# A change to a kernel

A Trainium2 kernel in raw Bass. Each change is traced through the code before it is run; then its result is given, and at the end why.

## The inputs

From the reference program:

~~~python
kernel_name = 'mk_vit_tower_d1_tok_img256_r4_06f017'
~~~

The reference program's inputs, by name, type and shape:

~~~text
x: float32 [32, 3, 64, 64]
L0_tok_W: float32 [64, 768]
L0_tok_b: float32 [64]
L0_attn_ln_g: float32 [64]
L0_attn_ln_b: float32 [64]
L0_attn_w_qkv: float32 [64, 768]
L0_attn_w_out: float32 [256, 64]
L0_attn_b_out: float32 [64]
L0_attn_res_kernel: float32 [8, 1, 33, 1]
L0_ffn_Wg: float32 [64, 8]
L0_ffn_bg: float32 [8]
L0_ffn_W1: float32 [8, 64, 128]
L0_ffn_b1: float32 [8, 128]
L0_ffn_W2: float32 [8, 128, 64]
L0_ffn_b2: float32 [8, 64]
~~~

## The kernel

This version passes the check below. Parts that the changes do not touch are left out, as marked.

~~~python
from contextlib import ExitStack
import numpy as np
import concourse.bass as bass
# ... lines 4 to 9 stand in the diff
IMAGES = 32
TOKENS = 16
PADS = 112
ROWS = TOKENS + 1
PER_TILE = 7
TILES = -(-IMAGES // PER_TILE)
D = 64
HEADS = 8
DH = 32
CHUNKS = 6
EXPERTS = 8
HIDDEN = 128
ITERS = 6
EPS = 1e-5
BLOCKS = [min(PER_TILE, IMAGES - PER_TILE * t) for t in range(TILES)]
R = [ROWS * n for n in BLOCKS]
OFF = [ROWS * PER_TILE * t for t in range(TILES)]
# ... lines 27 to 32 stand in the diff
P119 = dict(tokb=D, bout=D, toep=C)
CST = dict(ident=128, blocks=RMAX, wcol=ROWS, wsym=ROWS, eye=ROWS, selw=PER_TILE, winv=ROWS,
           before=EXPERTS * EXPERTS, farl=RMAX, farr=2 * RMAX)
def starts(widths):
    out, at = {}, 0
    for name, w in widths.items():
        out[name] = (at, at + w)
        at += w
    return out, at
def vit_layer(nc, x_in, p128_in, p65_in, p119_in, b2_in, cst_in, out):
    with ExitStack() as ctx:
        def sb(name, shape, dt=F32):
            return ctx.enter_context(nc.sbuf_tensor(name, shape, dt))
        def sem(name):
            return ctx.enter_context(nc.semaphore(name))
# ... lines 48 to 55 left out
        b2 = sb("b2", [EXPERTS, D])
# ... lines 57 to 63 left out
        def const(name, rows=128):
            return cst[0:rows, colc[name][0]:colc[name][1]]
# ... lines 66 to 68 left out
        w2 = v128("w2").rearrange("p (e d) -> p e d", e=EXPERTS)
        wqk = v65("wqk").rearrange("p (c m) -> p c m", c=4)
        wg = v65("wg", D + 1)
        w1 = v65("w1", D + 1).rearrange("p (e h) -> p e h", e=EXPERTS)
        toep = v119("toep").rearrange("p (h c) -> p h c", h=HEADS)
        ident = const("ident")
        h = sb("h", [RMAX, TILES, D])
        base = sb("base", [RMAX, TILES, D])
# ... lines 77 to 95 left out
        colw = sb("colw", [PER_TILE, 3, HEADS, ROWS])
        peak = sb("peak", [RMAX, 2])
        peak2 = sb("peak2", [2, 1])
        peakd = sb("peakd", [2, 2])
# ... lines 100 to 113 stand in the diff
        zT = sb("zT", [D + 1, TILES, RMAX])
        gate = sb("gate", [RMAX, EXPERTS])
        over = sb("over", [RMAX, EXPERTS, EXPERTS])
        tied = sb("tied", [RMAX, EXPERTS, EXPERTS])
        rank = sb("rank", [RMAX, EXPERTS])
# ... lines 119 to 125 stand in the diff
        def bank(b, rows, cols):
            return ps[0:rows, b, 0:cols]
        B_EMB, B_XT, B_QK, B_V, B_SCORE = 0, 1, 2, 3, 4
        def B_GRAM(t): return 0 if t < 3 else 1
        def B_COLS(t): return 2 if t < 3 else 3
        def B_AT(n): return 4 + n % 3
        B_TOEP, B_WVO, B_PEAK = 7, 7, 7
        def B_ITER(t): return 2 + t
        B_YV, B_ATT, B_FFN, B_MISC, B_UP, B_PICK = 0, 1, 2, 3, 4, 6
        def at3(t): return (t if t < 3 else t - 3) * C
        x_in_sem = [sem(f"x_loaded{t}") for t in range(TILES)]
        tokw_loaded, p128_loaded, p65_loaded = sem("tokw_loaded"), sem("p128_loaded"), sem("p65_loaded")
        p119_loaded, cst_loaded, b2_loaded = sem("p119_loaded"), sem("cst_loaded"), sem("b2_loaded")
        stored = sem("stored")
        wvo_done, emb_done, xt_done, qk_done, v_done = (sem(n) for n in (
            "wvo_done", "emb_done", "xt_done", "qk_done", "v_done"))
        score_done, cols_done, gram_done, at_done = (sem(n) for n in (
            "score_done", "cols_done", "gram_done", "at_done"))
        toep_done, peakT_done, peakb_done = sem("toep_done"), sem("peakT_done"), sem("peakb_done")
        x2_done, prod_done = sem("x2_done"), sem("prod_done")
        yv_done, att_done, zt_done, gate_done = (sem(n) for n in ("yv_done", "att_done", "zt_done", "gate_done"))
        up_done, pickT_done, pickb_done, ffn_done = (sem(n) for n in (
            "up_done", "pickT_done", "pickb_done", "ffn_done"))
        dve_step = sem("dve_step")
        setup_done = sem("setup_done")
        emb_read, arg_ready, xc_ready = sem("emb_read"), sem("arg_ready"), sem("xc_ready")
# ... lines 152 to 165 stand in the diff
        def x_tile(t, c):
            at = CHUNKS * OFF[t] + c * R[t]
            return x_sb[:, at:at + R[t]]
        def blocks(t, ap):
            return ap[:, :, None, :].broadcast_to([R[t], ap.shape[1], BLOCKS[t], ROWS])
# ... lines 171 to 179 stand in the diff
            sp.dma_start(p128[:, 0:CHUNKS * D], p128_in[:, 0:CHUNKS * D]).then_inc(tokw_loaded, 16)
            for t in range(TILES):
                cols = slice(CHUNKS * OFF[t], CHUNKS * (OFF[t] + R[t]))
                sp.dma_start(x_sb[:, cols], x_in[:, cols]).then_inc(x_in_sem[t], 16)
            for t in range(TILES):
                sp.wait_ge(res_ready, t + 1)
                sp.dma_start(out[OFF[t]:OFF[t] + R[t], :], res[0:R[t], t, :]).then_inc(stored, 16)
            sp.wait_ge(stored, 16 * TILES)
        @block.gpsimd
# ... lines 189 to 199 stand in the diff
                pool.wait_ge(arg_ready, 2 * (t + 1))
                nc.gpsimd.tensor_tensor(rstd[r, t, :], powarg[r, t, :], exponent[r, :],
                                        ALU.pow).then_inc(rstd_ready, 1)
            for t in range(TILES):
                r = slice(0, R[t])
                pool.wait_ge(xc_ready, 2 * (t + 1))
                nc.gpsimd.tensor_tensor(base[r, t, :], h[r, t, :], v119("bout")[r, :],
                                        ALU.add).then_inc(base_step, 1)
# ... lines 208 to 213 stand in the diff
                nc.gpsimd.tensor_tensor(rstd[r, t, 0:1], powarg[r, t, 0:1], exponent[r, 0:1],
                                        ALU.pow).then_inc(rstd2_ready, 1)
        @block.scalar
        def _(act):
# ... lines 218 to 221 left out
            act.dma_start(b2[:, :], b2_in).then_inc(b2_loaded, 16)
            act.wait_ge(wvo_done, 1)
            nc.scalar.copy(wvo[:, :], bank(B_WVO, D, HEADS * D)).then_inc(wvo_ready, 1)
# ... lines 225 to 232 stand in the diff
                    r = slice(0, R[t])
                    act.wait_ge(xt_done, t + 1)
                    cols = slice(OFF[t], OFF[t] + R[t])
                    nc.scalar.activation(
                        xnT[:, cols].rearrange("p (n s) -> p n s", s=ROWS)[:, :, 1:ROWS],
                        bank(B_XT, D, R[t]).rearrange("p (n s) -> p n s", s=ROWS)[:, :, 1:ROWS],
                        ACT.Identity, bias=ln[:, 1:2], scale=ln[:, 0:1]).then_inc(xnT_ready, 1)
# ... lines 240 to 242 left out
                    nc.scalar.activation(qk[:, t % 2, 0:2, 0:R[t]],
                                         bank(B_QK, 128, 2 * R[t]).rearrange("p (c n) -> p c n", c=2),
                                         ACT.Copy, scale=DH ** -0.5).then_inc(q_ready, 1)
                    nc.scalar.activation(qk[:, t % 2, 2:4, 0:R[t]],
                                         ps[:, B_QK, 2 * R[t]:4 * R[t]].rearrange("p (c n) -> p c n", c=2),
                                         ACT.Copy).then_inc(q_ready, 1)
                    act.wait_ge(v_done, t + 1)
# ... lines 250 to 283 stand in the diff
                        act.wait_ge(up_done, 2 * t + half + 1)
                        if t >= 2 and half == 0:
                            act.wait_ge(hidm_ready, 2 * (t - 1))
                        nc.scalar.activation(hid[:, t % 2, 4 * half:4 * half + 4, 0:R[t]],
                                             bank(B_UP + half, HIDDEN, 4 * R[t]).rearrange(
                                                 "p (e n) -> p e n", e=4),
                                             ACT.Gelu).then_inc(hid_ready, 1)
                if s < TILES:
                    act.wait_ge(zt_done, s + 1)
                    nc.scalar.copy(zT[0:D, s, 0:R[s]], bank(B_MISC, D, R[s])).then_inc(zT_ready, 1)
        @block.vector
        def _(dve):
            steps = [0]
            def own(instruction):
                steps[0] += 1
                instruction.then_inc(dve_step, 1)
                dve.wait_ge(dve_step, steps[0])
            tt, ts, stt = nc.vector.tensor_tensor, nc.vector.tensor_scalar, nc.vector.scalar_tensor_tensor
            dve.wait_ge(cst_loaded, 16)
# ... lines 303 to 311 stand in the diff
                r = slice(0, R[t])
                own(nc.vector.bn_stats(stats[r, t, :], src))
                own(nc.vector.bn_aggr(moments[r, t, :], stats[r, t, :]))
            def embed(t):
                r = slice(0, R[t])
                dve.wait_ge(emb_done, t + 1)
                tt(h[r, t, :], bank(B_EMB, R[t], D), v119("tokb")[r, :], ALU.add).then_inc(emb_read, 1)
                dve.wait_ge(emb_read, t + 1)
                layernorm_stats(t, h[r, t, :])
                ts(powarg[r, t, 0:1], moments[r, t, 1:2], EPS, None, ALU.add).then_inc(arg_ready, 1)
                ts(powarg[r, t, 1:2], moments[r, t, 1:2], 1.0 + EPS, EPS * EPS, ALU.mult, ALU.add
                   ).then_inc(arg_ready, 1)
            def normalise(t):
                r = slice(0, R[t])
                dve.wait_ge(rstd_ready, t + 1)
                ts(xc[r, t, :], h[r, t, :], moments[r, t, 0:1], rstd[r, t, 1:2], ALU.subtract, ALU.mult
                   ).then_inc(xc_ready, 1)
                ts(h2[r, t, :], h[r, t, :], moments[r, t, 0:1], rstd[r, t, 0:1], ALU.subtract, ALU.mult
                   ).then_inc(xc_ready, 1)
            def scores_out(t):
                r = slice(0, R[t])
# ... lines 333 to 335 left out
                for j in range(4):
                    dve.wait_ge(score_done, 4 * t + j + 1)
                    nc.vector.tensor_reduce(
                        score[r, p, j:HEADS:4, :],
                        bank(B_SCORE + j, R[t], 2 * R[t]).rearrange("p (a g c) -> p a c g", a=2, c=ROWS),
# ... lines 341 to 343 left out
                tt(score[r, p], score[r, p], smax[r, p, :, None].broadcast_to([R[t], HEADS, ROWS]),
                   ALU.subtract).then_inc(score_ready, 1)
            def softmax(t):
                r = slice(0, R[t])
                p = t % 2
                wcol = const("wcol", R[t])[:, None, :].broadcast_to([R[t], HEADS, ROWS])
                wsym = const("wsym", R[t])[:, None, :].broadcast_to([R[t], HEADS, ROWS])
                dve.wait_ge(e_ready, t + 1)
                own(tt(e[r, p], e[r, p], wcol, ALU.mult))
                own(nc.vector.tensor_reduce(z[r, p, :], e[r, p], AX, ALU.add))
                own(nc.vector.reciprocal(rz[r, p, :], z[r, p, :]))
                own(tt(e[r, p], e[r, p], rz[r, p, :, None].broadcast_to([R[t], HEADS, ROWS]), ALU.mult))
# ... lines 356 to 364 stand in the diff
                if 1 <= t <= TILES:
                    normalise(t - 1)
                if t >= 2:
                    scores_out(t - 2)
                if t >= 2:
                    if t == 2:
                        dve.wait_ge(pool_setup, 7)
                    softmax(t - 2)
            def column_peaks(tiles, rows, count):
                dve.wait_ge(cols_done, count)
                n = len(tiles)
                t0 = tiles[0]
                own(tt(colw[0:rows, 0:n].rearrange("p t h c -> p (t h) c"),
                       ps[0:rows, B_COLS(t0), at3(t0):at3(t0) + n * C].rearrange("p (h c) -> p h c", c=ROWS),
                       const("winv", rows)[:, None, :].broadcast_to([rows, n * HEADS, ROWS]), ALU.mult))
# ... lines 380 to 382 left out
            dve.wait_ge(a_ready, 2 * TILES)
            column_peaks([0, 1, 2], PER_TILE, 3)
            column_peaks([3], PER_TILE, TILES)
            column_peaks([4], BLOCKS[4], TILES)
            nc.vector.tensor_reduce(peak[:, :], peaks[:, :, :], AX, ALU.max).then_inc(peak_ready, 1)
            dve.wait_ge(peakT_done, 1)
            own(nc.vector.tensor_reduce(peak2[:, :], bank(B_PEAK, 2, RMAX), AX, ALU.max))
            ts(peakd[:, :], ident[0:2, 0:2], peak2[:, 0:1], None, ALU.mult).then_inc(peakd_ready, 1)
# ... lines 391 to 435 stand in the diff
                tt(h2[r, t, :], base[r, t, :], bank(B_ATT, R[t], D), ALU.add).then_inc(h2_read, 1)
                dve.wait_ge(h2_read, t + 1)
                layernorm_stats(t, h2[r, t, :])
                ts(powarg[r, t, 0:1], moments[r, t, 1:2], EPS, None, ALU.add).then_inc(arg2_ready, 1)
                dve.wait_ge(rstd2_ready, t + 1)
                ts(zn[r, t, :], h2[r, t, :], moments[r, t, 0:1], rstd[r, t, 0:1], ALU.subtract, ALU.mult
                   ).then_inc(zn_ready, 1)
            def choose(t):
                r = slice(0, R[t])
                shape = [R[t], EXPERTS, EXPERTS]
                dve.wait_ge(gate_done, t + 1)
                nc.vector.tensor_copy(gate[r, :], bank(B_MISC, R[t], EXPERTS)).then_inc(gate_read, 1)
                dve.wait_ge(gate_read, t + 1)
                other = gate[r, None, :].broadcast_to(shape)
                mine = gate[r, :, None].broadcast_to(shape)
                own(tt(tied[r], other, mine, ALU.is_equal))
                own(tt(over[r], other, mine, ALU.is_gt))
                own(tt(tied[r], tied[r], const("before", R[t]).rearrange("p (e j) -> p e j", e=EXPERTS), ALU.mult))
                own(tt(over[r], over[r], tied[r], ALU.add))
                own(nc.vector.tensor_reduce(rank[r, :], over[r], AX, ALU.add))
                ts(pick[r, t, :], rank[r, :], 2.0, None, ALU.is_lt).then_inc(pick_ready, 1)
            def pick_out(t):
# ... lines 458 to 461 left out
                src = bank(B_MISC, EXPERTS, R[t])
                nc.vector.tensor_copy(pickT[:, p, 0:R[t]], src).then_inc(pickT_ready, 1)
                nc.vector.tensor_copy(pickTb[:, p, 0:R[t]], src).then_inc(pickT_ready, 1)
            def pick_hidden(t, half):
                p = t % 2
                dve.wait_ge(pickb_done, 2 * t + half + 1)
                dve.wait_ge(hid_ready, 2 * t + half + 1)
                tt(hidm[:, p, 4 * half:4 * half + 4, 0:R[t]], hid[:, p, 4 * half:4 * half + 4, 0:R[t]],
                   bank(B_PICK + half, HIDDEN, 4 * R[t]).rearrange("p (e n) -> p e n", e=4), ALU.mult
                   ).then_inc(hidm_ready, 1)
            def result(t):
                r = slice(0, R[t])
# ... lines 474 to 479 stand in the diff
                    attention_out(s)
                if s >= 1:
                    pick_out(s - 1)
                    pick_hidden(s - 1, 0)
                    pick_hidden(s - 1, 1)
                    result(s - 1)
# ... lines 486 to 491 stand in the diff
                          start=True, stop=True)
            last.then_inc(wvo_done, 1)
            def embed(t):
# ... lines 495 to 499 left out
                for c in range(CHUNKS):
                    last = mm(bank(B_EMB, R[t], D), x_tile(t, c), tokw[:, c, :],
                              start=(c == 0), stop=(c == CHUNKS - 1))
                last.then_inc(emb_done, 1)
            def turn(t):
# ... lines 505 to 509 left out
                nc.tensor.transpose(bank(B_XT, D, R[t]), xc[0:R[t], t, :], ident[0:R[t], 0:R[t]]
                                    ).then_inc(xt_done, 1)
            def project(t):
                cols = xnT[:, OFF[t]:OFF[t] + R[t]]
# ... lines 514 to 520 stand in the diff
                    last = mm(ps[:, B_QK, c * R[t]:(c + 1) * R[t]], wqk[:, c, :], cols, start=True, stop=True)
                last.then_inc(qk_done, 1)
                if t == 0:
                    pe.wait_ge(wvo_ready, 1)
                if t >= 1:
                    pe.wait_ge(v_ready, t)
                mm(bank(B_V, R[t], HEADS * D), cols, wvo[:, :], start=True, stop=True).then_inc(v_done, 1)
            def scores(t):
                p = t % 2
                pe.wait_ge(q_ready, 2 * (t + 1))
                if t == 0:
                    pe.wait_ge(setup_done, 2)
                    pe.wait_ge(wvo_ready, 1)
                for j in range(4):
                    if t >= 1:
                        pe.wait_ge(score_read, 4 * (t - 1) + j + 1)
                    g = slice(32 * j, 32 * j + 1 + BLOCKS[t])
                    q = slice(32 * j, 32 * j + 32)
                    mm(bank(B_SCORE + j, R[t], 2 * R[t]).rearrange("p (a n) -> p a n", a=2),
                       farl[g, 0:R[t]], farr[g, :, 0:R[t]], start=True, stop=False, skip_group_check=True)
                    for half in range(2):
                        last = mm(ps[0:R[t], B_SCORE + j, half * R[t]:(half + 1) * R[t]],
                                  qk[q, p, half, 0:R[t]], qk[q, p, 2 + half, 0:R[t]],
                                  start=False, stop=True, skip_group_check=True)
                    last.then_inc(score_done, 1)
            def gram(t):
                r = slice(0, R[t])
                pe.wait_ge(a_ready, 2 * t + 1)
                mm(ps[0:BLOCKS[t], B_COLS(t), at3(t):at3(t) + C], const("selw", R[t])[:, 0:BLOCKS[t]],
                   a[r, t].rearrange("p h c -> p (h c)"), start=True, stop=True).then_inc(cols_done, 1)
# ... lines 551 to 567 stand in the diff
                    embed(s)
                if 1 <= s <= TILES:
                    turn(s - 1)
# ... lines 571 to 577 left out
            pe.wait_ge(v_ready, TILES)
# ... lines 579 to 585 left out
            nc.tensor.transpose(bank(B_PEAK, 2, RMAX), peak[:, :], ident[0:RMAX, 0:RMAX]
                                ).then_inc(peakT_done, 1)
            pe.wait_ge(peakd_ready, 1)
            mm(bank(B_PEAK, RMAX, 2), ones2[:, :], peakd[:, :], start=True, stop=True).then_inc(peakb_done, 1)
            pe.wait_ge(at_ready, 2 * TILES)
# ... lines 591 to 633 stand in the diff
                if t >= 1:
                    pe.wait_ge(pickT_ready, 2 * t)
                nc.tensor.transpose(bank(B_MISC, D, R[t]), zn[0:R[t], t, :], ident[0:R[t], 0:R[t]]
                                    ).then_inc(zt_done, 1)
            def gates(t):
                pe.wait_ge(zT_ready, t + 1)
                mm(bank(B_MISC, R[t], EXPERTS), zT[:, t, 0:R[t]], wg, start=True, stop=True
                   ).then_inc(gate_done, 1)
            def up(t):
                for half in range(2):
                    if t >= 1:
                        pe.wait_ge(hid_ready, 2 * (t - 1) + half + 1)
                    for k in range(4):
                        last = mm(ps[:, B_UP + half, k * R[t]:(k + 1) * R[t]], w1[:, 4 * half + k, :],
                                  zT[:, t, 0:R[t]], start=True, stop=True)
                    last.then_inc(up_done, 1)
            def picks(t):
                pe.wait_ge(pick_ready, t + 1)
                nc.tensor.transpose(bank(B_MISC, EXPERTS, R[t]), pick[0:R[t], t, :], ident[0:R[t], 0:R[t]]
                                    ).then_inc(pickT_done, 1)
                pe.wait_ge(pickT_ready, 2 * (t + 1))
                for half in range(2):
# ... lines 656 to 662 stand in the diff
                if t == 0:
                    pe.wait_ge(b2_loaded, 16)
                if t >= 1:
                    pe.wait_ge(res_ready, t)
                mm(bank(B_FFN, R[t], D), pickT[:, t % 2, 0:R[t]], b2[:, :], start=True, stop=False)
                for k in range(EXPERTS):
                    if k % 4 == 0:
                        pe.wait_ge(hidm_ready, 2 * t + k // 4 + 1)
                    last = mm(bank(B_FFN, R[t], D), hidm[:, t % 2, k, 0:R[t]], w2[:, k, :],
                              start=False, stop=(k == EXPERTS - 1))
                last.then_inc(ffn_done, 1)
# ... lines 674 to 686 left out
def shape_constants():
    row = np.arange(RMAX)
    image, place = row // ROWS, row % ROWS
    w = np.where(place == 0, np.sqrt(PADS), 1.0)
    wc = np.where(np.arange(ROWS) == 0, np.sqrt(PADS), 1.0)
    parts = {}
    parts["ident"] = np.eye(128)
# ... lines 694 to 700 stand in the diff
    farl, farr = np.zeros((128, RMAX)), np.zeros((128, 2, RMAX))
    for j in range(4):
        farl[32 * j] = -FAR
# ... lines 704 to 707 left out
    parts["farl"], parts["farr"] = farl, farr.reshape(128, -1)
    cols, n = starts(CST)
    out = np.zeros((128, n), np.float32)
    for name, (lo, hi) in cols.items():
        out[:len(parts[name]), lo:hi] = parts[name]
    return out
def pack(rows, widths, parts):
    cols, n = starts(widths)
    out = np.zeros((rows, n), np.float32)
    for name, (lo, hi) in cols.items():
        out[:len(parts[name]), lo:hi] = parts[name]
    return out
def kernel(x, L0_tok_W, L0_tok_b, L0_attn_ln_g, L0_attn_ln_b, L0_attn_w_qkv, L0_attn_w_out, L0_attn_b_out,
# ... lines 721 to 723 left out
    x, W, tok_b, g, b, w_qkv, w_out, b_out, rk, Wg, bg, W1, b1, W2, b2 = (np.asarray(i) for i in (
# ... lines 725 to 727 left out
    rows = np.zeros((CHUNKS, 128, IMAGES, ROWS), np.float32)
    rows[..., 1:] = patches
    rows = rows.reshape(CHUNKS, 128, ALL_ROWS).transpose(1, 0, 2)
    x_l = np.concatenate([rows[:, :, OFF[t]:OFF[t] + R[t]].reshape(128, -1) for t in range(TILES)], axis=1)
    wout_bd = np.zeros((2, 4, DH, 4, D), np.float32)
    for j in range(4):
        wout_bd[:, j, :, j, :] = w_out.reshape(2, 4, DH, D)[:, j]
    toep = np.zeros((PER_TILE, ROWS, HEADS, ROWS), np.float32)
# ... lines 736 to 738 left out
    p128 = pack(128, P128, dict(
# ... lines 740 to 742 left out
        w2=W2.transpose(1, 0, 2).reshape(HIDDEN, -1)))
    p65 = pack(D + 1, P65, dict(
        wqk=w_qkv[:, :2 * HEADS * DH],
        ln=np.stack([g, b], axis=1),
        wg=np.concatenate([Wg, bg[None, :]], axis=0),
        w1=np.concatenate([W1.transpose(1, 0, 2).reshape(D, -1), b1.reshape(1, -1)], axis=0)))
    p119 = pack(RMAX, P119, dict(
        tokb=np.broadcast_to(tok_b, (RMAX, D)), bout=np.broadcast_to(b_out, (RMAX, D)),
        toep=toep.reshape(RMAX, -1)))
    arrays = {"x_l": x_l, "p128": p128, "p65": p65, "p119": p119, "b2": np.ascontiguousarray(b2),
              "cst": shape_constants()}
    nc = bacc.Bacc("TRN2", target_bir_lowering=False, num_devices=1)
    args = [nc.dram_tensor(f"{n}_dram", a.shape, F32, kind="ExternalInput").ap() for n, a in arrays.items()]
# ... lines 756 to 759 left out
    return np.ascontiguousarray(got.reshape(IMAGES, ROWS, D)[:, 1:, :])
~~~

## The check

Each version is built for the chip and then run in the instruction-level simulator with its race detector on. The run must end, and the outputs must be finite and agree with the reference within bounds. A version can fail by a data race, a semaphore race, a deadlock, NaN or inf, wrong values, a read of memory that it has not written, or a refusal by the build. The simulator fills memory that was never written with NaN and refuses most reads of bytes that still belong to an earlier tile.

## Change 1, to the kernel above

~~~diff
--- before.py
+++ after.py
@@ -4,6 +4,7 @@
 from concourse import mybir
 F32 = mybir.dt.float32
 BF16 = mybir.dt.bfloat16
+F16 = mybir.dt.float16
 ALU = mybir.AluOpType
 ACT = mybir.ActivationFunctionType
 AX = mybir.AxisListType.X
@@ -27,6 +28,8 @@
 RMAX = R[0]
 ALL_ROWS = ROWS * IMAGES
 C = HEADS * ROWS
+WIDE = 128
+ALPHA = 3.5
 FAR = float(2.0 ** 100)
 P128 = dict(tokw=CHUNKS * D, wvT=2 * D, woutbd=2 * 4 * D, w2=EXPERTS * D)
 P65 = dict(wqk=2 * HEADS * DH, ln=2, wg=EXPERTS, w1=EXPERTS * HIDDEN)
@@ -100,14 +103,23 @@
         scale = sb("scale", [RMAX, 1])
         rscale = sb("rscale", [RMAX, 1])
         ones2 = sb("ones2", [2, RMAX])
-        bd = sb("bd", [RMAX, TILES, HEADS, RMAX])
-        bd2 = sb("bd2", [RMAX, TILES, HEADS, RMAX])
-        aT = sb("aT", [RMAX, TILES, HEADS, RMAX])
+        bd = sb("bd", [RMAX, TILES, 2, HEADS, WIDE], F16)
+        bd2 = sb("bd2", [RMAX, TILES, 2, HEADS, WIDE], F16)
+        aT = sb("aT", [RMAX, TILES, 2, HEADS, WIDE], F16)
+        a16 = sb("a16", [RMAX, TILES, 2, HEADS, ROWS], F16)
+        x16 = sb("x16", [RMAX, TILES, 2, HEADS, ROWS], F16)
+        x2_16 = sb("x2_16", [RMAX, TILES, 2, HEADS, ROWS], F16)
+        w16 = sb("w16", [RMAX, TILES, 2, HEADS, ROWS], F16)
+        eye16 = sb("eye16", [RMAX, ROWS], F16)
+        blocks16 = sb("blocks16", [RMAX, RMAX], F16)
+        ident16 = sb("ident16", [128, 128], F16)
+        v3 = sb("v3", [RMAX, TILES, 3, HEADS * D], BF16)
+        vrest = sb("vrest", [RMAX, 2, HEADS * D])
         toepbd = sb("toepbd", [RMAX, HEADS, RMAX])
         xm = sb("xm", [RMAX, TILES, HEADS, ROWS])
-        xv = sb("xv", [RMAX, TILES, HEADS, ROWS])
         xw = sb("xw", [RMAX, TILES, HEADS, ROWS])
-        yv = sb("yv", [RMAX, 2, HEADS * D])
+        yv3 = sb("yv3", [RMAX, 2, 3, HEADS * D], BF16)
+        yvrest = sb("yvrest", [RMAX, 2, HEADS * D])
         farl = sb("farl", [128, RMAX], BF16)
         farr = sb("farr", [128, 2, RMAX], BF16)
         zn = sb("zn", [RMAX, TILES, D])
@@ -119,7 +131,7 @@
         pick = sb("pick", [RMAX, TILES, EXPERTS])
         pickT = sb("pickT", [EXPERTS, 2, RMAX])
         pickTb = sb("pickTb", [EXPERTS, 2, RMAX], BF16)
-        spread = sb("spread", [EXPERTS, EXPERTS, HIDDEN], BF16)
+        onehot = sb("onehot", [EXPERTS, EXPERTS, HIDDEN], BF16)
         hid = sb("hid", [HIDDEN, 2, EXPERTS, RMAX])
         hidm = sb("hidm", [HIDDEN, 2, EXPERTS, RMAX])
         ps = ctx.enter_context(nc.psum_tensor("ps", [128, 8, 512], F32))
@@ -152,14 +164,22 @@
         k_ready, score_ready, score_read = sem("k_ready"), sem("score_ready"), sem("score_read")
         a_ready, abd_ready = sem("a_ready"), sem("abd_ready")
         peak_ready, peakd_ready = sem("peak_ready"), sem("peakd_ready")
-        x_ready, xbd_ready, w_ready, x2bd_ready = (sem(n) for n in ("x_ready", "xbd_ready", "w_ready", "x2bd_ready"))
+        ah_ready = sem("ah_ready")
+        al_ready = sem("al_ready")
+        x_ready, xbd_ready, w_ready, x2l_ready, x2bd_ready = (sem(n) for n in (
+            "x_ready", "xbd_ready", "w_ready", "x2l_ready", "x2bd_ready"))
+        xh_ready, x2h_ready, wh_ready = sem("xh_ready"), sem("x2h_ready"), sem("wh_ready")
+        xl_ready, wl_ready = sem("xl_ready"), sem("wl_ready")
+        x2bd_act_ready = sem("x2bd_act_ready")
+        v_cut, v_cut_step = sem("v_cut"), sem("v_cut_step")
+        yv1_ready, yvrest_ready, yv2_ready, yv3_ready = (sem(n) for n in (
+            "yv1_ready", "yvrest_ready", "yv2_ready", "yv3_ready"))
         h2_read, arg2_ready, zn_ready = sem("h2_read"), sem("arg2_ready"), sem("zn_ready")
         gate_read, pick_ready, pickT_ready, hidm_ready, res_ready = (sem(n) for n in (
             "gate_read", "pick_ready", "pickT_ready", "hidm_ready", "res_ready"))
         wvo_ready, xnT_ready, q_ready, v_ready, e_ready = (sem(n) for n in (
             "wvo_ready", "xnT_ready", "q_ready", "v_ready", "e_ready"))
-        at_ready, yv_ready, zT_ready, hid_ready = (sem(n) for n in (
-            "at_ready", "yv_ready", "zT_ready", "hid_ready"))
+        at_ready, zT_ready, hid_ready = sem("at_ready"), sem("zT_ready"), sem("hid_ready")
         xbd_act_ready = sem("xbd_act_ready")
         pool_setup, rstd_ready, rstd2_ready, base_ready, base_step = (sem(n) for n in (
             "pool_setup", "rstd_ready", "rstd2_ready", "base_ready", "base_step"))
@@ -171,9 +191,17 @@
         def mask(t, heads=HEADS):
             m = const("blocks", R[t])[:, 0:R[t]].rearrange("p (g c) -> p g c", c=ROWS)
             return m[:, None, :, :].broadcast_to([R[t], heads, BLOCKS[t], ROWS])
+        def spread(engine_tt, dst, src, t, n):
+            r = slice(0, R[t])
+            shape = [R[t], 2 * HEADS, n, ROWS]
+            m = blocks16[r, 0:n * ROWS].rearrange("p (g c) -> p g c", c=ROWS)
+            return engine_tt(
+                dst[r, t, :, :, 0:n * ROWS].rearrange("p s h (g c) -> p (s h) g c", c=ROWS),
+                src[r, t].rearrange("p s h c -> p (s h) c")[:, :, None, :].broadcast_to(shape),
+                m[:, None, :, :].broadcast_to(shape), ALU.mult)
         def by_image(ap):
             return ap.rearrange("p h (g c) -> p h g c", c=ROWS)
-        ACT_BLOCKS = 3
+        ACT_BLOCKS = 2
         block = ctx.enter_context(nc.Block())
         @block.sync
         def _(sp):
@@ -189,11 +217,13 @@
         def _(pool):
             for n, (part, value) in enumerate((
                     (exponent[:], -0.5), (xnT[:], 0.0), (v[64:RMAX, TILES - 1, :], 0.0), (peaks[:], 0.0),
-                    (ones2[:], 1.0), (zT[D:D + 1, :, :], 1.0), (base[64:RMAX, TILES - 1, :], 0.0))):
+                    (ones2[:], 1.0), (zT[D:D + 1, :, :], 1.0), (base[64:RMAX, TILES - 1, :], 0.0),
+                    *((m[:, 0:TILES - 1, :, :, RMAX:], 0.0) for m in (bd, bd2, aT)),
+                    *((m[:, TILES - 1, :, :, R[-1]:], 0.0) for m in (bd, bd2, aT)))):
                 if n:
                     pool.wait_ge(pool_setup, n)
                 nc.gpsimd.memset(part, value).then_inc(pool_setup, 1)
-            pool.wait_ge(pool_setup, 7)
+            pool.wait_ge(pool_setup, 13)
             pool.wait_ge(p119_loaded, 16)
             for t in range(TILES):
                 r = slice(0, R[t])
@@ -208,6 +238,29 @@
                 pool.wait_ge(base_step, t + 1)
                 nc.gpsimd.tensor_tensor(base[r, t, :], base[r, t, :], h2[r, t, :],
                                         ALU.add).then_inc(base_ready, 1)
+            for t in range(TILES):
+                r = slice(0, R[t])
+                pool.wait_ge(v_ready, t + 1)
+                nc.gpsimd.tensor_copy(v3[r, t, 0], v[r, t]).then_inc(v_cut_step, 1)
+                pool.wait_ge(v_cut_step, 3 * t + 1)
+                nc.gpsimd.tensor_tensor(vrest[r, t % 2], v[r, t], v3[r, t, 0], ALU.subtract).then_inc(v_cut_step, 1)
+                pool.wait_ge(v_cut_step, 3 * t + 2)
+                nc.gpsimd.tensor_copy(v3[r, t, 1], vrest[r, t % 2]).then_inc(v_cut_step, 1)
+                pool.wait_ge(v_cut_step, 3 * t + 3)
+                nc.gpsimd.tensor_tensor(v3[r, t, 2], vrest[r, t % 2], v3[r, t, 1], ALU.subtract).then_inc(v_cut, 1)
+            def second_x(t, count):
+                pool.wait_ge(xh_ready, count)
+                nc.gpsimd.tensor_tensor(x16[0:R[t], t, 1], xm[0:R[t], t], x16[0:R[t], t, 0], ALU.subtract
+                                        ).then_inc(xl_ready, 1)
+            for t in range(TILES):
+                second_x(t, t + 1)
+            with pool.Fori(0, ITERS) as it:
+                for t in range(TILES):
+                    pool.wait_ge(wh_ready, it * TILES + (t + 1))
+                    nc.gpsimd.tensor_tensor(w16[0:R[t], t, 1], xw[0:R[t], t], w16[0:R[t], t, 0], ALU.subtract
+                                            ).then_inc(wl_ready, 1)
+                for t in range(TILES):
+                    second_x(t, it * TILES + (TILES + t + 1))
             for t in range(TILES):
                 r = slice(0, R[t])
                 pool.wait_ge(arg2_ready, t + 1)
@@ -225,8 +278,11 @@
             def softmax_exp(t):
                 act.wait_ge(score_ready, t + 1)
                 nc.scalar.activation(e[0:R[t], t % 2], score[0:R[t], t % 2], ACT.Exp).then_inc(e_ready, 1)
+            def first_a(t):
+                act.wait_ge(a_ready, 2 * t + 1)
+                nc.scalar.copy(a16[0:R[t], t, 0], a[0:R[t], t]).then_inc(ah_ready, 1)
             act.wait_ge(p65_loaded, 16)
-            act.wait_ge(pool_setup, 3)
+            act.wait_ge(pool_setup, 13)
             ln = v65("ln")
             for t in range(TILES + 1):
                 if t < TILES:
@@ -250,34 +306,67 @@
                     nc.scalar.copy(v[r, t, :], bank(B_V, R[t], HEADS * D)).then_inc(v_ready, 1)
                 if t >= 1:
                     softmax_exp(t - 1)
+                if t >= 2:
+                    first_a(t - 2)
+            first_a(TILES - 1)
             for n in range(2 * TILES):
-                t, half = n // 2, n % 2
+                t, part = n // 2, n % 2
                 act.wait_ge(at_done, n + 1)
-                nc.scalar.copy(aT[0:R[t], t, 4 * half:4 * half + 4, 0:R[t]],
-                               bank(B_AT(n), R[t], 4 * R[t]).rearrange("p (h n) -> p h n", h=4)
+                nc.scalar.copy(aT[0:R[t], t, part, :, 0:R[t]],
+                               ps[0:R[t], B_AT(n), :].bitcast(F16).rearrange("p (h n) -> p h n", h=HEADS)[:, :, 0:R[t]]
                                ).then_inc(at_ready, 1)
+            def spread_last(dst, src, t):
+                r = slice(0, R[t])
+                for g in range(BLOCKS[t] - ACT_BLOCKS, BLOCKS[t]):
+                    last = nc.scalar.activation(
+                        dst[r, t, :, :, ROWS * g:ROWS * g + ROWS].rearrange("p s h c -> p (s h) c"),
+                        src[r, t].rearrange("p s h c -> p (s h) c"), ACT.Copy,
+                        scale=const("blocks", R[t])[:, ROWS * g:ROWS * g + 1])
+                return last
+            def first_x(t, count):
+                act.wait_ge(x_ready, count)
+                nc.scalar.copy(x16[0:R[t], t, 0], xm[0:R[t], t]).then_inc(xh_ready, 1)
             def spread_x(t, count):
-                r = slice(0, R[t])
-                act.wait_ge(x_ready, count)
-                for g in range(BLOCKS[t] - ACT_BLOCKS, BLOCKS[t]):
-                    last = nc.scalar.activation(bd[r, t, :, ROWS * g:ROWS * g + ROWS], xm[r, t], ACT.Copy,
-                                                scale=const("blocks", R[t])[:, ROWS * g:ROWS * g + 1])
-                last.then_inc(xbd_act_ready, 1)
-            for t in range(TILES):
-                if t == 0:
-                    act.wait_ge(gram_done, TILES)
-                    act.wait_ge(at_done, 2 * TILES)
-                spread_x(t, t + 1)
+                act.wait_ge(xl_ready, count)
+                spread_last(bd, x16, t).then_inc(xbd_act_ready, 1)
+            def first_x2_w(t, count):
+                r = slice(0, R[t])
+                act.wait_ge(w_ready, count)
+                nc.scalar.activation(x2_16[r, t, 0], ps[r, B_ITER(t), 0:C].rearrange("p (h c) -> p h c", c=ROWS),
+                                     ACT.Copy, scale=-1.0 / 7.0).then_inc(x2h_ready, 1)
+                nc.scalar.copy(w16[r, t, 0], xw[r, t]).then_inc(wh_ready, 1)
+            def spread_x2(t, count):
+                act.wait_ge(x2l_ready, count)
+                spread_last(bd2, x2_16, t).then_inc(x2bd_act_ready, 1)
+            act.wait_ge(at_done, 2 * TILES)
+            act.wait_ge(gram_done, TILES)
+            for t in range(TILES):
+                first_x(t, t + 1)
+                if t >= 1:
+                    spread_x(t - 1, t)
             with act.Fori(0, ITERS) as it:
                 for t in range(TILES):
-                    spread_x(t, it * TILES + (TILES + t + 1))
+                    first_x2_w(t, it * TILES + (t + 1))
+                    if t == 0:
+                        spread_x(TILES - 1, it * TILES + TILES)
+                    else:
+                        spread_x2(t - 1, it * TILES + t)
+                for t in range(TILES):
+                    first_x(t, it * TILES + (TILES + t + 1))
+                    if t == 0:
+                        spread_x2(TILES - 1, it * TILES + TILES)
+                    else:
+                        spread_x(t - 1, it * TILES + (TILES + t))
+            spread_x(TILES - 1, (ITERS + 1) * TILES)
             for s in range(TILES + 1):
                 if s < TILES:
                     act.wait_ge(yv_done, s + 1)
                     if s >= 2:
                         act.wait_ge(att_done, s - 1)
-                    nc.scalar.activation(yv[0:R[s], s % 2, :], bank(B_YV, R[s], HEADS * D), ACT.Copy,
-                                         scale=0.25).then_inc(yv_ready, 1)
+                    nc.scalar.activation(yv3[0:R[s], s % 2, 0], bank(B_YV, R[s], HEADS * D), ACT.Copy,
+                                         scale=1.0 / ALPHA).then_inc(yv1_ready, 1)
+                    act.wait_ge(yvrest_ready, s + 1)
+                    nc.scalar.copy(yv3[0:R[s], s % 2, 1], yvrest[0:R[s], s % 2]).then_inc(yv2_ready, 1)
                 if s >= 1:
                     t = s - 1
                     for half in range(2):
@@ -303,9 +392,12 @@
             nc.vector.tensor_copy(farl[:, :], const("farl")).then_inc(setup_done, 1)
             nc.vector.tensor_copy(farr[:, :, :], const("farr").rearrange("p (a n) -> p a n", a=2)
                                   ).then_inc(setup_done, 1)
-            nc.vector.tensor_copy(spread[:, :, :],
+            nc.vector.tensor_copy(onehot[:, :, :],
                                   ident[0:EXPERTS, 0:EXPERTS][:, :, None].broadcast_to(
                                       [EXPERTS, EXPERTS, HIDDEN])).then_inc(setup_done, 1)
+            nc.vector.tensor_copy(eye16[:, :], const("eye", RMAX)).then_inc(setup_done, 1)
+            nc.vector.tensor_copy(blocks16[:, :], const("blocks", RMAX)).then_inc(setup_done, 1)
+            nc.vector.tensor_copy(ident16[:, :], ident).then_inc(setup_done, 1)
             dve.wait_ge(p119_loaded, 16)
             tt(by_image(toepbd[:, :, :]), blocks(0, toep), mask(0), ALU.mult).then_inc(setup_done, 1)
             def layernorm_stats(t, src):
@@ -356,9 +448,13 @@
                 tt(a[r, t], e[r, p], wsym, ALU.mult).then_inc(a_ready, 1)
                 own(nc.vector.tensor_reduce(z[r, p, :], e[r, p], AX, ALU.add))
                 nc.vector.tensor_reduce(peaks[r, 0, t:t + 1], z[r, p, :], AX, ALU.max).then_inc(a_ready, 1)
+                if t == 0:
+                    dve.wait_ge(setup_done, 7)
+                dve.wait_ge(ah_ready, t + 1)
                 dve.wait_ge(a_ready, 2 * t + 1)
-                tt(by_image(bd[r, t, :, 0:R[t]]), blocks(t, a[r, t]), mask(t), ALU.mult
-                   ).then_inc(abd_ready, 1)
+                tt(a16[r, t, 1], a[r, t], a16[r, t, 0], ALU.subtract).then_inc(al_ready, 1)
+                dve.wait_ge(al_ready, t + 1)
+                spread(tt, bd, a16, t, BLOCKS[t]).then_inc(abd_ready, 1)
             for t in range(TILES + 2):
                 if t < TILES:
                     embed(t)
@@ -391,45 +487,64 @@
             dve.wait_ge(peakb_done, 1)
             own(nc.vector.tensor_reduce(scale[:, :], bank(B_PEAK, RMAX, 2), AX, ALU.mult))
             own(nc.vector.reciprocal(rscale[:, :], scale[:, :]))
+            def new_x(t, count):
+                r = slice(0, R[t])
+                prod = ps[r, B_ITER(t), C:2 * C].rearrange("p (h c) -> p h c", c=ROWS)
+                dve.wait_ge(prod_done, count)
+                stt(xm[r, t], xm[r, t], 13.0 / 4.0, prod, ALU.mult, ALU.add).then_inc(x_ready, 1)
             def spread_x(t, count):
-                r = slice(0, R[t])
-                n = BLOCKS[t] - ACT_BLOCKS
-                dve.wait_ge(x_ready, count)
-                out4 = bd[r, t, :, 0:n * ROWS].rearrange("p h (g c) -> p h g c", c=ROWS)
-                in4 = xm[r, t][:, :, None, :].broadcast_to([R[t], HEADS, n, ROWS])
-                m4 = const("blocks", R[t])[:, 0:n * ROWS].rearrange("p (g c) -> p g c", c=ROWS)
-                tt(out4, in4, m4[:, None, :, :].broadcast_to([R[t], HEADS, n, ROWS]), ALU.mult
-                   ).then_inc(xbd_ready, 1)
-                stt(xv[r, t], xm[r, t], 7.0 / 64.0,
-                    const("eye", R[t])[:, None, :].broadcast_to([R[t], HEADS, ROWS]),
-                    ALU.mult, ALU.add).then_inc(xbd_ready, 1)
-            for t in range(TILES):
-                r = slice(0, R[t])
-                if t == 0:
-                    dve.wait_ge(gram_done, TILES)
-                    dve.wait_ge(at_done, 2 * TILES)
+                dve.wait_ge(xl_ready, count)
+                spread(tt, bd, x16, t, BLOCKS[t] - ACT_BLOCKS).then_inc(xbd_ready, 1)
+            def new_w(t, count):
+                r = slice(0, R[t])
+                dve.wait_ge(x2_done, count)
+                stt(xw[r, t], ps[r, B_ITER(t), 0:C].rearrange("p (h c) -> p h c", c=ROWS), 2.0 / 49.0, xm[r, t],
+                    ALU.mult, ALU.subtract).then_inc(w_ready, 1)
+            def second_x2(t, count):
+                r = slice(0, R[t])
+                dve.wait_ge(x2h_ready, count)
+                stt(x2_16[r, t, 1], ps[r, B_ITER(t), 0:C].rearrange("p (h c) -> p h c", c=ROWS), -1.0 / 7.0,
+                    x2_16[r, t, 0], ALU.mult, ALU.subtract).then_inc(x2l_ready, 1)
+            def spread_x2(t, count):
+                dve.wait_ge(x2l_ready, count)
+                spread(tt, bd2, x2_16, t, BLOCKS[t] - ACT_BLOCKS).then_inc(x2bd_ready, 1)
+            dve.wait_ge(gram_done, TILES)
+            dve.wait_ge(at_done, 2 * TILES)
+            for t in range(TILES):
+                r = slice(0, R[t])
                 ts(xm[r, t].rearrange("p h c -> p (h c)"), ps[r, B_GRAM(t), at3(t):at3(t) + C],
-                   rscale[r, 0:1], 4.0, ALU.mult, ALU.mult).then_inc(x_ready, 1)
-                spread_x(t, t + 1)
+                   rscale[r, 0:1], ALPHA, ALU.mult, ALU.mult).then_inc(x_ready, 1)
+                if t >= 1:
+                    spread_x(t - 1, t)
             with dve.Fori(0, ITERS) as it:
                 for t in range(TILES):
-                    r = slice(0, R[t])
-                    x2 = ps[r, B_ITER(t), 0:C].rearrange("p (h c) -> p h c", c=ROWS)
-                    dve.wait_ge(x2_done, it * TILES + (t + 1))
-                    dve.wait_ge(xbd_ready, it * (2 * TILES) + 2 * (t + 1))
-                    stt(xw[r, t], x2, -1.0 / 256.0, xv[r, t], ALU.mult, ALU.add).then_inc(w_ready, 1)
-                    tt(by_image(bd2[r, t, :, 0:R[t]]), blocks(t, x2), mask(t), ALU.mult
-                       ).then_inc(x2bd_ready, 1)
+                    new_w(t, it * TILES + (t + 1))
+                    if t == 0:
+                        spread_x(TILES - 1, it * TILES + TILES)
+                    else:
+                        second_x2(t - 1, it * TILES + t)
+                        spread_x2(t - 1, it * TILES + t)
                 for t in range(TILES):
-                    r = slice(0, R[t])
-                    prod = ps[r, B_ITER(t), C:2 * C].rearrange("p (h c) -> p h c", c=ROWS)
-                    dve.wait_ge(prod_done, it * TILES + (t + 1))
-                    stt(xm[r, t], xm[r, t], 13.0 / 4.0, prod, ALU.mult, ALU.add).then_inc(x_ready, 1)
-                    spread_x(t, it * TILES + (TILES + t + 1))
+                    if t == 0:
+                        second_x2(TILES - 1, it * TILES + TILES)
+                    new_x(t, it * TILES + (t + 1))
+                    if t == 0:
+                        spread_x2(TILES - 1, it * TILES + TILES)
+                    else:
+                        spread_x(t - 1, it * TILES + (TILES + t))
+            spread_x(TILES - 1, (ITERS + 1) * TILES)
             dve.wait_ge(toep_done, 1)
             dve.wait_ge(base_ready, TILES)
             own(tt(base[:, :, :], base[:, :, :],
                    bank(B_TOEP, RMAX, TILES * D).rearrange("p (t d) -> p t d", t=TILES), ALU.add))
+            def rest_of_yv(t):
+                r = slice(0, R[t])
+                p = t % 2
+                dve.wait_ge(yv1_ready, t + 1)
+                stt(yvrest[r, p], bank(B_YV, R[t], HEADS * D), 1.0 / ALPHA, yv3[r, p, 0], ALU.mult, ALU.subtract
+                    ).then_inc(yvrest_ready, 1)
+                dve.wait_ge(yv2_ready, t + 1)
+                tt(yv3[r, p, 2], yvrest[r, p], yv3[r, p, 1], ALU.subtract).then_inc(yv3_ready, 1)
             def attention_out(t):
                 r = slice(0, R[t])
                 dve.wait_ge(att_done, t + 1)
@@ -474,6 +589,8 @@
                 dve.wait_ge(ffn_done, t + 1)
                 tt(res[r, t, :], h2[r, t, :], bank(B_FFN, R[t], D), ALU.add).then_inc(res_ready, 1)
             for s in range(TILES + 1):
+                if s < TILES:
+                    rest_of_yv(s)
                 if s >= 1:
                     choose(s - 1)
                 if s < TILES:
@@ -486,6 +603,12 @@
         @block.tensor
         def _(pe):
             mm = nc.tensor.matmul
+            def parts_product(out, stationary, moving, more=()):
+                steps = [(stationary[:, i], moving[:, j]) for i in range(stationary.shape[1])
+                         for j in range(moving.shape[1])] + list(more)
+                for i, (lhsT, rhs) in enumerate(steps):
+                    last = mm(out, lhsT, rhs, start=(i == 0), stop=(i == len(steps) - 1))
+                return last
             pe.wait_ge(p128_loaded, 16)
             for c in range(2):
                 last = mm(ps[0:D, B_WVO, c * 4 * D:(c + 1) * 4 * D], wvT[:, c, :], woutbd[:, c, :],
@@ -514,7 +637,7 @@
                 pe.wait_ge(xnT_ready, t + 1)
                 if t == 0:
                     pe.wait_ge(p65_loaded, 16)
-                    pe.wait_ge(pool_setup, 7)
+                    pe.wait_ge(pool_setup, 13)
                 if t >= 1:
                     pe.wait_ge(q_ready, 2 * t)
                 for c in range(4):
@@ -551,17 +674,16 @@
                 pe.wait_ge(abd_ready, t + 1)
                 for k in range(HEADS):
                     at = at3(t) + k * ROWS
-                    last = mm(ps[r, B_GRAM(t), at:at + ROWS], bd[r, t, k, 0:R[t]], a[r, t, k, :],
-                              start=True, stop=True)
+                    last = parts_product(ps[:, B_GRAM(t), at:at + ROWS], bd[r, t, :, k], a16[r, t, :, k])
                 last.then_inc(gram_done, 1)
             def turn_a(n):
-                t, half = n // 2, n % 2
+                t, part = n // 2, n % 2
                 r = slice(0, R[t])
                 if n >= 3:
                     pe.wait_ge(at_ready, n - 2)
-                for k in range(4):
-                    last = nc.tensor.transpose(ps[r, B_AT(n), k * R[t]:(k + 1) * R[t]],
-                                               bd[r, t, 4 * half + k, 0:R[t]], ident[r, r])
+                out16 = ps[:, B_AT(n), :].bitcast(F16).rearrange("p (h n) -> p h n", h=HEADS)
+                for k in range(HEADS):
+                    last = nc.tensor.transpose(out16[:, k, 0:R[t]], bd[r, t, part, k, :], ident16[r, r])
                 last.then_inc(at_done, 1)
             for s in range(TILES + 2):
                 if s < TILES:
@@ -591,43 +713,47 @@
             with pe.Fori(0, ITERS) as it:
                 for t in range(TILES):
                     r = slice(0, R[t])
-                    pe.wait_ge(xbd_ready, it * (2 * TILES) + (2 * t + 1))
+                    pe.wait_ge(xbd_ready, it * TILES + (t + 1))
                     pe.wait_ge(xbd_act_ready, it * TILES + (t + 1))
                     for k in range(HEADS):
-                        last = mm(ps[r, B_ITER(t), k * ROWS:(k + 1) * ROWS], bd[r, t, k, 0:R[t]],
-                                  xm[r, t, k, :], start=True, stop=True)
+                        last = parts_product(ps[:, B_ITER(t), k * ROWS:(k + 1) * ROWS],
+                                             bd[r, t, :, k], x16[r, t, :, k])
                     last.then_inc(x2_done, 1)
                 for t in range(TILES):
                     r = slice(0, R[t])
-                    pe.wait_ge(w_ready, it * TILES + (t + 1))
+                    pe.wait_ge(wl_ready, it * TILES + (t + 1))
                     pe.wait_ge(x2bd_ready, it * TILES + (t + 1))
+                    pe.wait_ge(x2bd_act_ready, it * TILES + (t + 1))
                     for k in range(HEADS):
-                        last = mm(ps[r, B_ITER(t), C + k * ROWS:C + (k + 1) * ROWS], bd2[r, t, k, 0:R[t]],
-                                  xw[r, t, k, :], start=True, stop=True)
+                        last = parts_product(ps[:, B_ITER(t), C + k * ROWS:C + (k + 1) * ROWS],
+                                             bd2[r, t, :, k], w16[r, t, :, k],
+                                             [(bd2[r, t, i, k], eye16[r, :]) for i in range(2)])
                     last.then_inc(prod_done, 1)
-            pe.wait_ge(setup_done, 4)
+            pe.wait_ge(setup_done, 7)
             for k in range(HEADS):
                 last = mm(bank(B_TOEP, RMAX, TILES * D).rearrange("p (t d) -> p t d", t=TILES),
                           toepbd[:, k, :], v[:, :, k * D:(k + 1) * D], start=(k == 0), stop=(k == HEADS - 1))
             last.then_inc(toep_done, 1)
             def x_times_v(t):
                 r = slice(0, R[t])
-                pe.wait_ge(xbd_ready, 2 * TILES * ITERS + 2 * t + 1)
+                pe.wait_ge(xbd_ready, TILES * ITERS + t + 1)
                 pe.wait_ge(xbd_act_ready, TILES * ITERS + t + 1)
-                if t >= 1:
-                    pe.wait_ge(yv_ready, t)
+                pe.wait_ge(v_cut, t + 1)
+                if t >= 1:
+                    pe.wait_ge(yvrest_ready, t)
                 for k in range(HEADS):
-                    last = mm(ps[r, B_YV, k * D:(k + 1) * D], bd[r, t, k, 0:R[t]],
-                              v[r, t, k * D:(k + 1) * D], start=True, stop=True)
+                    last = parts_product(ps[:, B_YV, k * D:(k + 1) * D], bd[r, t, :, k],
+                                         v3[r, t, :, k * D:(k + 1) * D])
                 last.then_inc(yv_done, 1)
             def a_times(t):
                 r = slice(0, R[t])
-                pe.wait_ge(yv_ready, t + 1)
+                pe.wait_ge(yv3_ready, t + 1)
                 if t >= 1:
                     pe.wait_ge(h2_read, t)
-                for k in range(HEADS):
-                    last = mm(bank(B_ATT, R[t], D), aT[r, t, k, 0:R[t]], yv[r, t % 2, k * D:(k + 1) * D],
-                              start=(k == 0), stop=(k == HEADS - 1))
+                steps = [(k, i, j) for k in range(HEADS) for i in range(2) for j in range(3)]
+                for n, (k, i, j) in enumerate(steps):
+                    last = mm(bank(B_ATT, 128, D), aT[r, t, i, k], yv3[r, t % 2, j, k * D:(k + 1) * D],
+                              start=(n == 0), stop=(n == len(steps) - 1))
                 last.then_inc(att_done, 1)
             def turn_z(t):
                 pe.wait_ge(zn_ready, t + 1)
@@ -656,7 +782,7 @@
                     if t >= 1:
                         pe.wait_ge(hidm_ready, 2 * (t - 1) + half + 1)
                     for k in range(4):
-                        last = mm(ps[:, B_PICK + half, k * R[t]:(k + 1) * R[t]], spread[:, 4 * half + k, :],
+                        last = mm(ps[:, B_PICK + half, k * R[t]:(k + 1) * R[t]], onehot[:, 4 * half + k, :],
                                   pickTb[:, t % 2, 0:R[t]], start=True, stop=True)
                     last.then_inc(pickb_done, 1)
             def down(t):
@@ -694,7 +820,7 @@
     parts["blocks"] = image[:, None] == image[None, :]
     parts["wcol"] = np.broadcast_to(wc * wc, (RMAX, ROWS))
     parts["wsym"] = w[:, None] / wc[None, :]
-    parts["eye"] = -15.0 / 16.0 * (place[:, None] == np.arange(ROWS))
+    parts["eye"] = 15.0 / 2.0 * (place[:, None] == np.arange(ROWS))
     parts["selw"] = w[:, None] * (image[:, None] == np.arange(PER_TILE))
     parts["winv"] = np.broadcast_to(1.0 / wc, (RMAX, ROWS))
     parts["before"] = np.broadcast_to(np.tril(np.ones((EXPERTS, EXPERTS)), -1).reshape(1, -1), (RMAX, EXPERTS ** 2))
~~~

### Trace

1. The diff, in order.
 - Constants: F16, WIDE=128, ALPHA=3.5.
 - SBUF: bd, bd2 and aT become [119,5,2,8,128] F16. New buffers are a16, x16, x2_16, w16, eye16, blocks16, ident16, v3, vrest, yv3 and yvrest. xv and yv go, and spread is renamed onehot.
 - Semaphores: many new ones (ah, al, xh, xl, wh, wl, x2h, x2l, v_cut and others). yv_ready is dropped.
 - Helper spread(); ACT_BLOCKS goes from 3 to 2.
 - Pool: six more memsets (13 in all), the v cut, second_x and the w16 loop.
 - ACT: first_a in the setup loop, a new aT copy, first_x, spread_x, first_x2_w, spread_x2 and the yv3 parts.
 - DVE: three more setup copies, a16 part 1 and a spread in softmax, a new iteration loop, rest_of_yv.
 - PE: parts_product, F16 transposes, changed waits.
 - Host: eye becomes 15/2.

2. Padding of the stationaries. Sizes: BLOCKS = 7,7,7,7,4; R = 119,119,119,119,68; C = 136. Do 128 columns read unwritten bytes? Pool clears `m[:, 0:TILES - 1, :, :, RMAX:]` (columns 119..127) and `m[:, TILES - 1, :, :, R[-1]:]` (68..127) for bd, bd2 and aT. The spreads and the aT copy write 0:R[t]. PE waits `pool_setup, 13` in project(0). The count is 7+3+3 = 13. Every stationary column has a writer.

3. setup_done. The increments are farl 1, farr 2, onehot 3, eye16 4, blocks16 5, ident16 6, toepbd 7. DVE waits 7 in softmax(0) before the spread that raises abd_ready. PE's gram waits on abd_ready, so ident16 and eye16 are ordered before PE reads them. The later PE wait for 7 matches.

4. Algebra. Let x = 3.5P. Then x2 = 12.25P², xw = (2/49)x2 - x = 0.5P² - 3.5P, and with eye 7.5 the factor is 0.5P² - 3.5P + 7.5. bd2 = -x2/7 = -1.75P². The product is 3.5·P²(-P²/4 + 7P/4 - 15/4), and adding 13/4·x gives 3.5P'. The output scale 1/ALPHA agrees.

5. Transposes in F16. One bank is 2048 bytes = 1024 F16 = 8·128. Head k starts at slot 128k, which is even. With R = 119 the count is odd; the Trainium skill's PSUM page says a 2-byte transpose writes slots in pairs and pairs the last with zero. Slot 128k+119 is zeroed, and the copy reads only 0:119. No harm comes from it.

6. The iteration banks, B_ITER(t) = 2..6. new_w(t) reads x2, then raises w_ready; ACT's first_x2_w(t) waits for it and reads the same bank; second_x2(t) waits x2h_ready. So the two engines never read one bank together. PE's product waits wl_ready, x2bd_ready and x2bd_act_ready, the last two after those reads.

7. The new ACT step in the setup phase. ACT's loop runs `for t in range(TILES + 1)`, and in trip t it serves tile t (`act.wait_ge(xt_done, t + 1)` up to v), then `softmax_exp(t - 1)` if t >= 1, then `first_a(t - 2)` if t >= 2. By hand:
 - trip 0: tile 0, through v_ready 1.
 - trip 1: tile 1, through v_ready 2, then softmax_exp(0), which waits score_ready 1 and raises e_ready to 1.
 - trip 2: tile 2, starting with xt_done 3; then softmax_exp(1), waiting score_ready 2; then first_a(0), which raises ah_ready to 1.

8. DVE's loop, `for t in range(TILES + 2)`:
 - trip 0: embed(0).
 - trip 1: embed(1), normalise(0).
 - trip 2: embed(2), normalise(1), scores_out(0) (score_ready 1), softmax(0).
 - trip 3: embed(3), normalise(2), scores_out(1) (score_ready 2), softmax(1).

 Inside softmax(0), after `.then_inc(a_ready, 1)` twice, stands the new `dve.wait_ge(ah_ready, t + 1)`, so ah_ready must reach 1 during DVE trip 2.

9. Can ah_ready reach 1 there? Its sole increment is in first_a, and first_a(0) sits in ACT trip 2 behind `act.wait_ge(score_ready, t + 1)` with t = 1, value 2. The printed increment of score_ready is the last line of scores_out, one per call, and softmax_exp's t + 1 fits that. Value 2 comes from scores_out(1) in DVE trip 3, behind the blocked wait in softmax(0). Thus DVE waits for ACT's first_a(0), ACT waits for score_ready 2, and that waits for DVE. A cycle.

10. Could the omitted lines open it? They would have to raise score_ready an extra time, which would let softmax_exp(1) read score before scores_out(1) has written it. A second link also holds: ACT trip 2 needs xt_done 3 first, the transpose of xc tile 2, and xc tile 2 is written by normalise(2) in DVE trip 3. The wait for it in turn() is among lines left out, but scores_out(1) alone closes the cycle. In the earlier version softmax(0) asked ACT only for e_ready 1, given in ACT trip 1, so no such loop existed.

11. The remaining places, briefly. The yv path: x_times_v waits yvrest_ready t after both readers of bank 0; yv3 slot s%2 is rewritten after att_done s-1; DVE's third part waits yv2_ready. These close. The v cut: waits 3t+1, 3t+2, 3t+3 match three v_cut_step increments per tile. F16 with BF16 operands in one matmul: the Trainium skill does not say whether this is refused, and no printed line decides it.

12. Weighing. Numbers, padding and bank order hold as far as printed. The ah_ready cycle is independent of timing: DVE stops in softmax(0), ACT stops in trip 2, and PE and Pool then starve. It is met in the setup phase on every schedule, before any output. The forecast is a hang.

Verdict before the run: it deadlocks (chance of passing: 3 in 100).

### Result

The version deadlocked.

~~~text
DeadlockException: Deadlock detected!
simulate(): machine quiescent with 18 timeline(s) still parked — deadlock:
  core 0 I-105: parked on SemWait { wait: SyncWait { sync_type: semaphore, id: 137, ant_name: Some("arg_ready"), wait_mode: sem_ge_imm, wait_value: Some(8), wait_reg: None }, receive_overhead_ns: 35 }
  core 0 I-1117: parked on SemWait { wait: SyncWait { sync_type: semaphore, id: 138, ant_name: Some("xc_ready"), wait_mode: sem_ge_imm, wait_value: Some(5), wait_reg: None }, receive_overhead_ns: 12 }
  core 0 I-265: parked on SemWait { wait: SyncWait { sync_type: semaphore, id: 114, ant_name: Some("xt_done"), wait_mode: sem_ge_imm, wait_value: Some(3), wait_reg: None }, receive_overhead_ns: 8 }
[cut]
~~~

## Trying a fix

Steps 9 and 10 found it. ACT parks at xt_done 3 in trip 2, step 10's earlier link. Pool's arg_ready 8 needs embed(3); xc_ready 5 is likely PE before transpose 2. The message is cut. first_a(t - 1) must directly follow softmax_exp(t - 1).

~~~diff
--- before.py
+++ after.py
@@ -307,7 +307,5 @@
                 if t >= 1:
                     softmax_exp(t - 1)
-                if t >= 2:
-                    first_a(t - 2)
-            first_a(TILES - 1)
+                    first_a(t - 1)
             for n in range(2 * TILES):
                 t, part = n // 2, n % 2
~~~

ACT trip 1 now raises e_ready 1, waits for a_ready 1 and raises ah_ready 1. DVE's softmax(0) reaches a_ready without asking ACT for more, so it can go on to normalise(2). All five tiles are still served once, in order, and ah_ready ends at 5. The printed iteration waits close. The left-out order of PE's final loop around rest_of_yv, and the new float16 arithmetic, remain risks, judged small. Chance of passing: 84 in 100.

The patched version passed the check.

The run confirms that the patch cures the deadlock and that no second fault shows; the patched version was not run on a chip. It adds no order beyond need: ACT's next trip already waits for work that DVE does after `a_ready` reaches 2t - 1. No overlap and no part of the change is given up. The cause reads `xc_ready` 5 through left-out lines of `turn()`, and says "likely".

## Why change 1 failed

The deciding rule comes from the code: each engine's stream meets its waits in program order, so an increment placed behind a wait is out of reach until that wait is met. Before the change, `softmax(0)` asked ACT only for `e_ready` 1, which ACT raises in trip 1. The cycle depends on no timing, so a chip would hang too (not run).

The trace in hindsight. The forecast was right. Steps 8 and 9 decided it: `softmax(0)` needs `ah_ready` 1, and `first_a(0)` sits in ACT trip 2 behind work that DVE feeds only in trip 3.

Step 9 is false in "ACT waits for score_ready 2": ACT parks earlier, on `xt_done` 3. Step 10 calls this "a second link", but it is the one met first; `score_ready` 2 would block only after it. Step 10 leaned in part on left-out lines of `turn()`.

The doubt of step 11 over F16 with BF16 operands is settled for the build and the simulator, since the patched version keeps those lines and passes. No second fault was named, and none showed.

To carry over. When a software-pipelined loop gains a handshake between two engines, list each engine's trips in order and check that no wait ahead of the new increment, in its engine's stream, needs work that the waiting engine does only after the new wait. The need may run through a third engine, as it does here through PE's transpose.
